# A change to a kernel

A Trainium2 kernel in raw Bass for eight cores. Each change is traced through the code before it is run; then its result is given, and at the end why.

## The inputs

From the reference program:

~~~python
kernel_name = 'mk_sandwich_d1_jaxref_1024_01be95'
def setup_inputs(seed: int = 0):
    np.random.seed(seed)
    _w = jnp.asarray
    def _L0_attn_setup():
        import jax, jax.numpy as jnp
        import numpy as np
        key = jax.random.key(seed)
        k1, k2, k3 = jax.random.split(key, 3)
        N, S, D = (8, 2048, 1024)
        x = jax.random.normal(k1, (N, S, D), dtype=jnp.float32)
        std = np.sqrt(2.0 / D).astype(np.float32)
        w_lhs = jax.random.normal(k2, (1, 1, D), dtype=jnp.float32) * std
        w_rhs = jax.random.normal(k3, (1, 1, D), dtype=jnp.float32) * std
        return {'x': x, 'w_lhs': w_lhs, 'w_rhs': w_rhs}
    _L0_attn_in = _L0_attn_setup()
    def _L0_ffn_setup():
        import jax, jax.numpy as jnp
        import numpy as np
        N_EXPERTS = 8
        TOP_K = 2
        D_MODEL = 1024
        HIDDEN = 4096
        ROUTED_H = 1024
        BATCH, SEQ = (2, 4096)
        key = jax.random.key(seed)
        ks = jax.random.split(key, 8)
        std = 0.02
        return {'x': jax.random.normal(ks[0], (BATCH, SEQ, D_MODEL), dtype=jnp.float32), 'w12': std * jax.random.normal(ks[1], (N_EXPERTS, 2 * ROUTED_H, D_MODEL), dtype=jnp.float32), 'w3': std * jax.random.normal(ks[2], (N_EXPERTS, D_MODEL, ROUTED_H), dtype=jnp.float32), 'shared_w1': std * jax.random.normal(ks[3], (HIDDEN, D_MODEL), dtype=jnp.float32), 'shared_w2': std * jax.random.normal(ks[4], (HIDDEN, D_MODEL), dtype=jnp.float32), 'shared_w3': std * jax.random.normal(ks[5], (D_MODEL, HIDDEN), dtype=jnp.float32), 'router_w': std * jax.random.normal(ks[6], (N_EXPERTS, D_MODEL), dtype=jnp.float32), 'expert_bias': jnp.zeros((N_EXPERTS,), dtype=jnp.float32)}
    _L0_ffn_in = _L0_ffn_setup()
    _d = {
        "L0_attn_x": _L0_attn_in["x"],
        "L0_attn_w_lhs": _L0_attn_in["w_lhs"],
        "L0_attn_w_rhs": _L0_attn_in["w_rhs"],
        "L0_ffn_w12": _L0_ffn_in["w12"],
        "L0_ffn_w3": _L0_ffn_in["w3"],
        "L0_ffn_shared_w1": _L0_ffn_in["shared_w1"],
        "L0_ffn_shared_w2": _L0_ffn_in["shared_w2"],
        "L0_ffn_shared_w3": _L0_ffn_in["shared_w3"],
        "L0_ffn_router_w": _L0_ffn_in["router_w"],
        "L0_ffn_expert_bias": _L0_ffn_in["expert_bias"],
    }
    _x0 = _d["L0_attn_x"]
    _d["L0_attn_x"] = jax.random.normal(jax.random.fold_in(jax.random.key(seed), 1), (8, 2048, 1024), dtype=_x0.dtype)
    del _x0
    return _d
~~~

## The kernel

This version passes the check below. Parts that the changes do not touch are left out, as marked.

~~~python
import numpy as np
import concourse.bass as bass
import concourse.mybir as mybir
from concourse.bass_utils import run_bass_kernel_spmd
F32 = mybir.dt.float32
BF16 = mybir.dt.bfloat16
I32 = mybir.dt.int32
U32 = mybir.dt.uint32
AX = mybir.AxisListType.X
ALU = mybir.AluOpType
ACT = mybir.ActivationFunctionType
P = 128
D = 1024
NCD = D // P
H_SH = 4096
NEXP = 8
RH = 1024
EPS = 1e-5
KB = 1024
NT = 16
T = NT * P
S_PIECES = [3, 3, 3, 3, 3, 3, 3, 3, 3, 3, 2]
UNITS = [[(u, u % 2)] for u in range(9)] + [[(9, 1), (10, 2)]]
NSU = len(UNITS)
assert sum(S_PIECES) * P == H_SH
DG = D + 2 * NEXP
NB = 16
XS_STRIDE = NB + 1
XS_BLOCKS = NEXP * XS_STRIDE + 2
YS_BLOCKS = 40
NR = 4
NCST = 2 * NR * NEXP + NB + 1 + NEXP
def _act_table_idx(nc, set_name):
    from concourse.hw_specs import get_activation_tables
    for idx, name in enumerate(get_activation_tables(nc.m.arch).keys()):
        if name == set_name:
            return idx
    raise KeyError(set_name)
def build_program():
    QB = 512
    NQB = T // QB
    QT_PER_B = QB // P
    nc = bass.Bass("TRN2", target_bir_lowering=False, dynamic_dma_scratch_size=8 * KB)
    x_d = nc.dram_tensor("x", [T, D], F32, kind="ExternalInput").ap()
    wl_d = nc.dram_tensor("wl", [P, NCD], F32, kind="ExternalInput").ap()
    wr_d = nc.dram_tensor("wr", [P, NCD], F32, kind="ExternalInput").ap()
    ws_d = [nc.dram_tensor(f"ws{u}", [P, n * 3 * KB], F32, kind="ExternalInput").ap()
            for u, n in enumerate(S_PIECES)]
    we_d = nc.dram_tensor("we", [2 * NEXP, P, 12 * KB], F32, kind="ExternalInput").ap()
    rwt_d = nc.dram_tensor("rwt", [P, NCD * NEXP], F32, kind="ExternalInput").ap()
    cst_d = nc.dram_tensor("cst", [P, 3 * P + NCST], F32, kind="ExternalInput").ap()
    x2s_d = nc.dram_tensor("x2s", [T, D], F32, kind="Internal").ap()
    xs_d = nc.dram_tensor("xs", [XS_BLOCKS * P, DG // 2], I32, kind="Internal").ap()
    ys_d = nc.dram_tensor("ys", [YS_BLOCKS * P, D], F32, kind="Internal").ap()
    out_d = nc.dram_tensor("out", [T, D], F32, kind="ExternalOutput").ap()
    ARENA_B = 215 * KB
    _arena = nc.alloc_sbuf_tensor("arena0", [P, ARENA_B], mybir.dt.uint8)
    SB_BASE = nc.lookup_mloc(_arena).addr
    def sb_at(name, shape, dtype, off):
        fb = int(np.prod(shape[1:])) * mybir.dt.size(dtype)
        assert 0 <= off and off + fb <= ARENA_B, (name, off)
        return nc.alloc_sbuf_tensor_at(name, shape, dtype, offset=SB_BASE + off)
    a_fm = sb_at("afm", [P, NCD, T], BF16, 0)
    n1_fm = sb_at("n1fm", [P, NCD, T], BF16, 32 * KB)
    n1_tm = [sb_at(f"n1tm{i}", [P, D], BF16, (68 + 2 * i) * KB) for i in range(NT)]
    P_T = [sb_at(f"pt{b}", [P, NT, QB], BF16, (100 + 16 * b) * KB) for b in range(NQB)]
# ... lines 67 to 90 left out
    def sb_ffn(name, shape, dtype):
        o = ffn_off[0]
        ffn_off[0] += (int(np.prod(shape[1:])) * mybir.dt.size(dtype) + 63) // 64 * 64
        return sb_at(name, shape, dtype, o)
    xT = sb_ffn("xT", [P, NCD, P], BF16)
    xst = sb_ffn("xst", [P, DG], BF16)
    G = sb_ffn("G", [P, D], BF16)
    GT = sb_ffn("GT", [P, NCD, P], BF16)
# ... lines 99 to 101 left out
    SG = [[sb_ffn(f"SG{b}_{j}", [P, 512], BF16) for j in range(5)] for b in range(2)]
# ... lines 103 to 110 left out
    def sb_seq(name, shape, dtype):
        nonlocal pp
        t = sb_at(name, shape, dtype, pp)
        fb = int(np.prod(shape[1:])) * mybir.dt.size(dtype)
        pp += (fb + 63) // 64 * 64
        return t
# ... lines 117 to 130 left out
    RC = NR * NEXP
# ... lines 132 to 137 left out
    M = sb_seq("M", [P, RC], BF16)
# ... lines 139 to 159 left out
    class Ps:
        def __init__(self):
            self.gs = []
        def alloc(self, name, shape, dtype=F32):
            g = nc.psum_tensor(name, shape, dtype)
            h = g.__enter__()
            self.gs.append(g)
            return h
        def close(self):
            for g in reversed(self.gs):
                g.__exit__(None, None, None)
            self.gs = []
# ... lines 172 to 196 left out
    def mksem(name):
        g = nc.semaphore(name)
        h = g.__enter__()
        sem_guards.append(g)
        return h
# ... lines 202 to 208 left out
    S = {n: mksem(n) for n in names}
    cnt = {n: 0 for n in names}
    _sem_name = {id(S[n]): n for n in names}
    def inc(s, n=1):
        cnt[_sem_name[id(s)]] += n
        return cnt[_sem_name[id(s)]]
    def cur(s):
        return cnt[_sem_name[id(s)]]
    ops = {"sync": [], "gpsimd": [], "tensor": [], "scalar": [], "vector": []}
    def E(eng, fn, drain=False):
        ops[eng].append((fn, drain))
    def W(eng, s, v):
        E(eng, lambda e, s=s, v=v: e.wait_ge(s, v))
    def dma(eng, out_ap, in_ap, s):
        v = inc(s, 16)
        E(eng, lambda e, o=out_ap, i=in_ap, ss=s: e.dma_start(out=o, in_=i).then_inc(ss, 16))
        return v
# ... lines 226 to 230 left out
    TBL_LNEXP = _act_table_idx(nc, "natural_log_exp_and_others")
    TBL_SIG = _act_table_idx(nc, "sigmoid_and_others")
    TBL_SILU = _act_table_idx(nc, "silu_and_others")
    def load_table(idx):
        E("scalar", lambda e, idx=idx: e.add_instruction(
            mybir.InstLoadActFuncSet(name=nc.get_next_instruction_name(),
                                     act_func_set_id=idx, ins=[], outs=[])))
    load_table(TBL_LNEXP)
    waited = {}
    def wt(eng, tok):
        if tok is None:
            return
        if tok[0] == "dec":
            E(eng, lambda e: e.wait_ge(S[tok[1]], tok[2]).then_inc(S[tok[1]], -tok[2]))
        elif tok[0] == "peek":
            W(eng, S[tok[1]], tok[2])
        elif waited.get((eng, tok[0]), 0) < tok[1]:
            waited[(eng, tok[0])] = tok[1]
            W(eng, S[tok[0]], tok[1])
    def put(eng, fn, sem, drain=False):
        v = inc(S[sem])
        E(eng, lambda e: fn(e).then_inc(S[sem], 1), drain)
        return (sem, v)
    def give(eng, fn, sem):
        E(eng, lambda e: fn(e).then_inc(S[sem], 1))
    def credit(eng, sem, n=1):
        E(eng, lambda e: e.sem_inc(S[sem], n))
    def mm(out, lhsT, rhs, start, stop):
        return lambda e: e.matmul(out, lhsT, rhs, start=start, stop=stop, skip_group_check=True)
    def load(eng, out, in_, sem):
        return (sem, dma(eng, out, in_, S[sem]))
    def load_s_piece(p):
        n, sl = S_PIECES[p], slot_of[p]
        dma("gpsimd", s_all[sl, n][:, 0:2 * n, :],
            ws_d[p][:, 0:n * 2 * KB].rearrange("p (a b) -> p a b", b=KB), S[f"ws{sl}"])
        dma("gpsimd", s_all[sl, n][:, 2 * n:3 * n, :],
            ws_d[p][:, n * 2 * KB:n * 3 * KB].rearrange("p (a b) -> p a b", b=KB), S[f"ws{sl}"])
        s_loaded[p] = (f"ws{sl}", cur(S[f"ws{sl}"]))
    def load_e_half(k, h):
        for q in range(3):
            dma("gpsimd", e_all[h][:, 4 * q:4 * q + 4, :],
                we_d[2 * k + h, :, 4 * q * KB:(4 * q + 4) * KB].rearrange("p (a b) -> p a b", b=KB),
                S[f"we{h}"])
        e_loaded[(k, h)] = (f"we{h}", cur(S[f"we{h}"]))
# ... lines 275 to 277 left out
    def V(fn, drain=True):
        E("vector", fn, drain)
    NXB = len(x_r)
    x_free, x_tok = {}, {}
    def x_load(n, buf):
        wt("sync", x_free.get(buf))
        x_tok[n] = load("sync", x_r[buf][:], x_tiled[n % NT], f"xl{buf}")
# ... lines 285 to 304 left out
    def moments(src, i, mv_):
        b = i % 2
        V(lambda e: e.bn_stats(bns[b][:, 0:6], src[:, 0:512]), False)
        V(lambda e: e.bn_stats(bns[b][:, 6:12], src[:, 512:1024]))
        V(lambda e: e.bn_aggr(mv_[:, 2 * i:2 * i + 2], bns[b][:]))
    def rsqrt(i, r_, ve_, tok):
        wt("gpsimd", tok)
        return put("gpsimd", lambda e: e.tensor_tensor(r_[:, i:i + 1], ve_[:, i:i + 1], mhalf[:], ALU.pow), "pool")
# ... lines 313 to 318 left out
    def tile(i):
        return slice(i * P, (i + 1) * P)
    def ln1_stats(i):
        wt("vector", x_tok[i])
        moments(x_r[i % NXB], i, mv1)
        t = put("vector", lambda e: e.tensor_scalar(
            ve1[:, i:i + 1], mv1[:, 2 * i + 1:2 * i + 2], float(EPS), None, ALU.add), "dve")
        r1_tok[i] = rsqrt(i, r1, ve1, t)
        if i == 1:
            wt("vector", w_tok)
            V(lambda e: e.tensor_mul(wprod[:], wlv[:], wrv[:]))
    def ln1_apply(i):
        wt("vector", r1_tok[i])
        t = put("vector", lambda e: e.tensor_scalar(
            nm1[:, i:i + 1], mv1[:, 2 * i:2 * i + 1], r1[:, i:i + 1], -1.0, ALU.mult, ALU.mult), "dve")
        wt("scalar", x_tok[i])
        wt("scalar", t)
        n1_tok[i] = x_free[i % NXB] = put("scalar", lambda e: e.activation(
            n1_tm[i][:], x_r[i % NXB][:], ACT.Identity, bias=nm1[:, i:i + 1], scale=r1[:, i:i + 1]), "act")
        if i + NXB < NT:
            x_load(i + NXB, i % NXB)
    def ln1_T(i):
        wt("tensor", n1_tok[i])
        wt("tensor", n1f_tok.get(i - 2))
        wt("tensor", tp_free.get(i % 2))
        for c in range(NCD):
            f = lambda e, c=c: e.transpose(tp[i % 2][:, c, :], n1_tm[i][:, c * P:(c + 1) * P], idnb[:])
            if c == NCD - 1:
                tp_tok[i] = put("tensor", f, "pe")
            else:
                E("tensor", f)
    def ln1_fm(i):
        wt("scalar", tp_tok[i])
        n1f_tok[i] = put("scalar", lambda e: e.activation(n1_fm[:, :, tile(i)], tp[i % 2][:], ACT.Copy), "act")
    def ln1_a(i):
        wt("vector", n1f_tok[i])
        af_tok[i] = put("vector", lambda e: e.tensor_tensor(
            a_fm[:, :, tile(i)], n1_fm[:, :, tile(i)],
            wprod[:].rearrange("p (c o) -> p c o", o=1).to_broadcast([P, NCD, P]), ALU.mult), "dve")
        wt("gpsimd", af_tok[i])
        wt("gpsimd", brow_tok.get(i - 2))
        sq_tok[i] = put("gpsimd", lambda e: e.tensor_tensor(
            sq[i % 2][:], a_fm[:, :, tile(i)], a_fm[:, :, tile(i)], ALU.mult), "pool")
# ... lines 362 to 383 left out
    def bound_columns(blk, o):
        wt("tensor", negb_tok[blk])
        wt("tensor", n1f_tok[QT_PER_B * blk + QT_PER_B])
        for s in range(QT_PER_B):
            f = mm(negp[o][:, s:s + 1], negb_row[0:1, tile(QT_PER_B * blk + s)], onesb[0:1, 0:1], True, True)
            if s == QT_PER_B - 1:
                t = put("tensor", f, "pe")
            else:
                E("tensor", f)
        wt("vector", t)
        negc_tok[blk] = tp_free[o] = put("vector", lambda e: e.tensor_copy(
            negc[:, QT_PER_B * blk:QT_PER_B * (blk + 1)], negp[o]), "dve")
    negc_tok, mir_tok, mir_free, te_free, begun = {}, {}, {}, [None], []
    def scores(b, it):
# ... lines 398 to 404 left out
        for c in range(NCD):
            f = mm(stp[k][:], a_fm[:, c, tile(it)], n1_fm[:, c, q], c == 0, twice and c == NCD - 1)
            if twice and c == NCD - 1:
                mm_s[0] = put("tensor", f, "pe")
            else:
# ... lines 410 to 414 left out
    def exp_first(b, it, k, n, twice, tok):
        wt("scalar", tok)
        if not twice:
            exp_tok[b] = stp_free[k] = put("scalar", lambda e: e.activation(
                P_T[b][:, it, :], stp[k][:], ACT.Exp), "act")
            return None
        wt("scalar", negc_tok[it // QT_PER_B])
        wt("scalar", mir_free.get(n % 4))
        return put("scalar", lambda e: e.activation(
            mir[n % 4][:], stp[k][:], ACT.Exp, bias=negc[:, it:it + 1]), "act")
# ... lines 425 to 444 left out
    def exp_second(bounds):
        for b, it, k, t in bounds:
            wt("scalar", t)
            exp_tok[b] = stp_free[k] = put("scalar", lambda e, b=b, it=it, k=k: e.activation(
                P_T[b][:, it, :], stp[k][:], ACT.Exp), "act")
    def mirror(copies):
        for b, it, h, t in copies:
            wt("vector", copies[-1][3])
            mir_tok[it // QT_PER_B] = te_free[0] = put("vector", lambda e, b=b, it=it, h=h: e.tensor_copy(
                P_T[it // QT_PER_B][:, QT_PER_B * b:QT_PER_B * (b + 1), (it % QT_PER_B) * P:(it % QT_PER_B + 1) * P],
                te[:, h, :].rearrange("p (j q) -> p j q", q=P)), "dve")
    ready = []
    half = []
    for s in range(NT + 3):
# ... lines 459 to 477 left out
        for _ in range(2):
            if ready:
                scores(*ready.pop(0))
        if i >= 0 and i % QT_PER_B == QT_PER_B - 1 and i < NT - 1:
            bound_columns(i // QT_PER_B, s % 2)
        if s == NT - 1:
            wt("sync", z_tok)
            for z in range(NEXP * XS_STRIDE, XS_BLOCKS):
                dma("sync", xs_z[:, z], zrow[:], S["s_z"])
            for z in range(24, YS_BLOCKS):
                dma("sync", ys_z[:, z], zrow[:, 0:512].bitcast(F32).rearrange("p (a d) -> p a d", a=1).to_broadcast([P, 2, 512]),
                    S["s_z"])
    bounds, copies = turn(half)
    exp_second(bounds)
    mirror(copies)
    half = [(g, exp_first(*g)) for g in begun]
    begun.clear()
    while half or ready:
        if ready:
            scores(*ready.pop(0))
        for g in half:
            bounds, copies = turn([g])
            exp_second(bounds)
            mirror(copies)
        half = [(g, exp_first(*g)) for g in begun]
        begun.clear()
    z_done = ("s_z", cur(S["s_z"]))
    av_tok, den_tok, y_free, ry_tok, r2_tok, x2_tok, n2a_tok, tp2_tok, n2_tok, logit_tok = (
        {}, {}, {}, {}, {}, {}, {}, {}, {}, {})
    def av(g):
        b, s = g // QT_PER_B, g % QT_PER_B
        o = g % 2
        wt("tensor", exp_tok[b if g == 0 else NQB - 1])
        wt("tensor", mir_tok.get(b if g == 0 else NQB - 2))
        wt("tensor", y_free.get(g - 2))
        wt("tensor", brow_free[NQB - 1])
        for it in range(NT):
            p = P_T[b][:, it, s * P:(s + 1) * P]
            for h in range(2):
                E("tensor", mm(avp[o][:, h * 512:(h + 1) * 512], p, n1_tm[it][:, h * 512:(h + 1) * 512],
                               it == 0, it == NT - 1))
            f = mm(denp[o][:], p, onesb[:, 0:1], it == 0, it == NT - 1)
            if it == NT - 1:
                av_tok[g] = put("tensor", f, "pe")
            else:
                E("tensor", f)
    def y1(g):
        o = g % 2
        s = slice(g, g + 1)
        wt("vector", av_tok[g])
        V(lambda e: e.tensor_copy(den[:, s], denp[o][:]), False)
        moments(avp[o], g, mvy)
        V(lambda e: e.scalar_tensor_tensor(d2y[:, s], den[:, s], float(EPS), den[:, s], ALU.mult, ALU.mult))
        t = put("vector", lambda e: e.tensor_add(vey[:, s], d2y[:, s], mvy[:, 2 * g + 1:2 * g + 2]), "dve")
        ry_tok[g] = rsqrt(g, ry, vey, t)
    def y2(g):
        o = g % 2
        s = slice(g, g + 1)
        wt("vector", x_tok[NT + g])
        wt("vector", x2_tok.get(g - 2))
        wt("vector", n2a_tok.get(g - 2))
        wt("vector", ry_tok[g])
        y_free[g] = x_free[g % 4] = put("vector", lambda e: e.scalar_tensor_tensor(
            x2t[o][:], avp[o][:], ry[:, s], x_r[g % 4][:], ALU.mult, ALU.add), "dve")
        V(lambda e: e.tensor_scalar(
            shift[:, s], mvy[:, 2 * g:2 * g + 1], ry[:, s], -1.0, ALU.mult, ALU.mult))
        moments(x2t[o], g, mv2)
        t = put("vector", lambda e: e.tensor_scalar(
            ve2[:, s], mv2[:, 2 * g + 1:2 * g + 2], float(EPS), None, ALU.add), "dve")
        r2_tok[g] = rsqrt(g, r2, ve2, t)
        wt("sync", y_free[g])
        x2_tok[g] = load("sync", x2s_tiled[g], x2t[o][:], f"x2{o}")
        if g + 4 < NT:
            x_load(NT + g + 4, g % 4)
    def n2a(g):
        o = g % 2
        s = slice(g, g + 1)
        wt("vector", r2_tok[g])
        t = put("vector", lambda e: e.tensor_scalar(
            nm2[:, s], mv2[:, 2 * g:2 * g + 1], r2[:, s], -1.0, ALU.mult, ALU.mult), "dve")
        wt("scalar", t)
        buf = g % NB2
        wt("scalar", buf_free.get(buf))
        n2a_tok[g] = put("scalar", lambda e: e.activation(
            n2tm[buf][:, 0:D], x2t[o][:], ACT.Identity, bias=nm2[:, s], scale=r2[:, s]), "act")
    def n2t(g):
        wt("tensor", n2a_tok[g])
        wt("tensor", n2_tok.get(g - 1))
        for c in range(NCD):
            f = lambda e, c=c: e.transpose(tp2[:, c, :], n2tm[g % NB2][:, c * P:(c + 1) * P], idnb[:])
            if c == NCD - 1:
                tp2_tok[g] = put("tensor", f, "pe")
            else:
                E("tensor", f)
        wt("vector", tp2_tok[g])
        n2_tok[g] = put("vector", lambda e: e.tensor_copy(n2_t[:, :, tile(g)], tp2[:]), "dve")
    def logits(g):
        wt("tensor", n2_tok[g])
        wt("tensor", pos_free.get(g // NR - 1))
        for c in range(NCD):
            f = mm(logit[:, (g % NR) * NEXP:(g % NR + 1) * NEXP], n2_fm[c][:, tile(g)], rwt_sb[:, c, :], c == 0, c == NCD - 1)
            if c == NCD - 1:
                logit_tok[g] = put("tensor", f, "pe")
            else:
                E("tensor", f)
    pos_free, pos_tok, idx_tok, sct, buf_free, M_tok = {}, {}, {}, {}, {}, {}
    RPOS = 128
    def e3(t, n=NEXP):
        return t[:].rearrange("p (i e) -> p i e", e=n)
    def over(t, n):
        return t[:].rearrange("p (o e) -> p o e", o=1).to_broadcast([P, n, NEXP])
    def route_a(q):
        wt("scalar", logit_tok[NR * q + NR - 1])
        wt("scalar", idx_tok.get(q - 1))
        t = put("scalar", lambda e: e.activation(sc[:], logit[:, 0:RC], ACT.Sigmoid), "act")
        wt("vector", t)
        wt("vector", c_tok)
        V(lambda e: e.tensor_add(vsc[:], sc[:], biasr))
        for i in range(NR):
            s = slice(i * NEXP, (i + 1) * NEXP)
            E("vector", lambda e, s=s: e.max(mx8[:, s], vsc[:, s]), i == NR - 1)
        for i in range(NR):
            s = slice(i * NEXP, (i + 1) * NEXP)
            E("vector", lambda e, s=s: e.max_index(ix8[:, s], mx8[:, s], vsc[:, s]), i == NR - 1)
        V(lambda e: e.tensor_copy(ixf[:], ix8[:]))
        for k, Ek in enumerate((E1, E2)):
            best = e3(ixf)[:, :, k:k + 1]
            V(lambda e, Ek=Ek, best=best: e.tensor_tensor(
                e3(Ek), iotaE.rearrange("p (i e) -> p i e", e=NEXP), best.to_broadcast([P, NR, NEXP]), ALU.is_equal),
              k == 1)
        M_tok[q] = put("vector", lambda e: e.tensor_add(M[:], E1[:], E2[:]), "dve", drain=True)
        for i in range(NR):
            s = slice(i * NEXP, (i + 1) * NEXP)
            E("vector", lambda e, i=i, s=s: e.tensor_mul(
                n2tm[(NR * q + i) % NB2][:, D:DG].bitcast(F32), M[:, s], sc[:, s]))
        for k in range(2):
            E("vector", lambda e, k=k: e.tensor_copy(eF[k][:, NR * q:NR * q + NR],
                                                     e3(ixf)[:, :, k:k + 1].rearrange("p i o -> p (i o)")), k == 1)
    def ranks(q):
        wt("tensor", M_tok[q])
        E("tensor", mm(logit[:, RPOS:RPOS + RC], ltri[:], M[:], True, False))
        for i in range(NR):
            n = NR - i
            f = mm(logit[:, RPOS + (i + 1) * NEXP:RPOS + (NR + 1) * NEXP].rearrange("p (i e) -> p i e", e=NEXP),
                   onesb[:], M[:, i * NEXP:(i + 1) * NEXP].rearrange("p (o e) -> p o e", o=1).to_broadcast([P, n, NEXP]),
                   False, i == NR - 1)
            if i == NR - 1:
                pos_tok[q] = put("tensor", f, "pe")
            else:
                E("tensor", f)
    def route_b(q):
        cols = slice(NR * q, NR * q + NR)
        wt("vector", pos_tok[q])
        V(lambda e: e.tensor_tensor(
            e3(tmp), logit[:, RPOS:RPOS + RC].rearrange("p (i e) -> p i e", e=NEXP), over(base, NR), ALU.add))
        pos_free[q] = put("vector", lambda e: e.tensor_add(
            base[:], base[:], logit[:, RPOS + RC:RPOS + RC + NEXP]), "dve")
        for k, Ek in enumerate((E1, E2)):
            V(lambda e, Ek=Ek: e.tensor_mul(prod[:], Ek[:], tmp[:]))
            V(lambda e, k=k: e.reduce_sum(slot[k][:, cols], e3(prod), axis=AX))
            idx_tok[q] = put("vector", lambda e, k=k: e.tensor_copy(idx[k][:, cols], slot[k][:, cols]), "dve")
    def scatter(i):
        b = i % NB2
        wt("gpsimd", idx_tok[i // NR])
        wt("gpsimd", n2a_tok[i])
        wt("gpsimd", z_done)
        for k in range(2):
            v = inc(S[f"sct{b}"], 16)
            E("gpsimd", lambda e, k=k: e.indirect_dma_start(
                out=xs_d[:, :], out_offset=bass.IndirectOffsetOnAxis(ap=idx[k][:, i:i + 1], axis=0),
                in_=n2tm[b][:].bitcast(I32), in_offset=None).then_inc(S[f"sct{b}"], 16))
        sct[i] = buf_free[b] = (f"sct{b}", v)
    for g in range(4):
        x_load(NT + g, g)
    wt("gpsimd", mm_s[0])
    load_s_piece(0)
    wt("vector", z_done)
    wt("scalar", z_done)
    load_table(TBL_SIG)
    for g in range(NT):
        av(g)
        y1(g)
        if g >= 1:
            n2a(g - 1)
        if g >= 6 and (g - 6) % NR == 0:
            for i in range(g - 6, g - 6 + NR):
                logits(i)
        if g >= 2:
            n2t(g - 2)
        y2(g)
        q, s = divmod(g - 6, NR)
        if q >= 0 and s == 0:
            route_a(q)
        if q >= 0 and s == 1:
            ranks(q)
        if q >= 0 and s == 2:
            route_b(q)
        if g >= 8:
            scatter(g - 8)
    load_table(TBL_SILU)
    def n2_turn(g):
        if g == NT - 2:
            n2a(NT - 1)
        n2t(g)
        if g == NT - 1:
            for i in range(NT - NR, NT):
                logits(i)
    wt("gpsimd", av_tok[NT - 1])
    load_e_half(0, 0)
    BT, BX = 2, 3
    pair_free = [y_free[NT - 2], y_free[NT - 1]]
    bank_free = [None] * 4
    grp = [0]
    bank_i = [0]
    banks = [0, 1]
    SG_free = [None, None]
    nblk = [0]
    state = {}
    e_done = {}
    rel = []
    hooks = []
    post = {"u": None}
    def p1(u, tb, j, mid=None):
        pr = grp[0] % 2
        grp[0] += 1
        piece, sl, jl = tiles_of[u][j]
        n = S_PIECES[piece]
        b = nblk[0] % 2
        wt("tensor", s_loaded[piece])
        wt("tensor", pair_free[pr])
        wt("tensor", n2_tok.get(4 * tb + 3))
        q = slice(tb * 512, (tb + 1) * 512)
        w = s_w12[sl, n]
        toks = []
        for k in range(2):
            for c in range(NCD):
                f = mm(hp[pr][k][:], w[:, jl, k, c, :], n2_fm[c][:, q], c == 0, c == NCD - 1)
                if c == NCD - 1:
                    toks.append(put("tensor", f, "pe"))
                else:
                    E("tensor", f)
            if k == 0:
                for r in rel:
                    r(toks[0])
                rel.clear()
                wt("scalar", toks[0])
                ta = put("scalar", lambda e: e.activation(sg[pr][:], hp[pr][0][:], ACT.Silu), "act")
                for r in rel_act:
                    r(ta)
                rel_act.clear()
                if mid is not None:
                    mid()
        wt("vector", ta)
        wt("vector", toks[1])
        wt("vector", SG_free[b])
        tv = put("vector", lambda e: e.tensor_mul(SG[b][j][:], sg[pr][:], hp[pr][1][:]), "dve")
        pair_free[pr] = tv
        last_p1[0] = toks[1]
        if hooks:
            hooks.pop(0)()
        return tv
    rel_act = []
    def then(*fs):
        def f():
            for g, a in fs:
                g(*a)
        return f
    add_tok = {}
    last_p1 = [None]
    def p2(u, tb, b, ready):
        tiles = tiles_of[u]
        wt("tensor", ready)
        for tt in range(4):
            ti = tb * 4 + tt
            for h in range(2):
                k = banks[bank_i[0] % len(banks)]
                bank_i[0] += 1
                wt("tensor", bank_free[k])
                for j, (piece, sl, jl) in enumerate(tiles):
                    w = s_w3[sl, S_PIECES[piece]]
                    f = mm(ob[k][:], SG[b][j][:, tt * P:(tt + 1) * P], w[:, jl, h * 512:(h + 1) * 512],
                           j == 0, j == len(tiles) - 1)
                    if j == len(tiles) - 1:
                        t = put("tensor", f, "pe")
                    else:
                        E("tensor", f)
                a = acc[ti][:, h * 512:(h + 1) * 512]
                if u == 0:
                    wt("scalar", t)
                    if ti == NT - 1:
                        wt("scalar", x2_tok[NT - 2])
                    bank_free[k] = put("scalar", lambda e, a=a, k=k: e.activation(a, ob[k][:], ACT.Copy), "act")
                else:
                    wt("vector", t)
                    if u == 1:
                        wt("vector", add_tok[(0, ti)])
                    if u == NEXP:
                        wt("vector", ya_tok[ti])
                    if u == NEXP + 1:
                        wt("vector", yk_tok[ti])
                    bank_free[k] = put("vector", lambda e, a=a, k=k: e.tensor_add(a, a, ob[k][:]), "dve")
                add_tok[(u, ti)] = bank_free[k]
            if u == NSU - 1 and tb == 3:
                final_stage(tt)()
        if u == NSU - 1 and tb < 3:
            i = 4 * tb
            hooks.extend([then((act_sum, (i,)), (dve_stats, (i + 1,))),
                          then((act_square, (i,)), (act_sum, (i + 2,))),
                          then((act_root, (i,)), (act_square, (i + 2,)), (final_out, (i + 1,))),
                          then((dve_stats, (i + 3,)), (act_root, (i + 2,)), (final_out, (i,))),
                          then((final_out, (i + 2,)), (final_out, (i + 3,)))])
        SG_free[b] = t
        return t
    regs = {}
    for eng, et in (("tensor", nc.tensor), ("scalar", nc.scalar), ("vector", nc.vector), ("sync", nc.sync)):
        regs[eng] = nc.alloc_register(et.engine, f"turns_{eng}")
    def load_regs(eng, turns):
        wt(eng, state["tab"])
        E(eng, lambda e: e.reg_load(regs[eng], turns))
    def loop(eng, body):
        keep = ops[eng]
        ops[eng] = inner = []
        reg = {}
        body(lambda: reg["i"])
        ops[eng] = keep
        n = regs[eng]
        def f(e):
            with e.If_ne(n, 0):
                with e.Fori(0, n) as i:
                    i.min_val, i.max_val = 0, 38
                    reg["i"] = i
                    for fn, dr in inner:
                        fn(e)
                        if dr:
                            e.drain()
        E(eng, f)
    def e_h(half, which):
        for c in range(NCD):
            f = mm(hp[half][which][:], xT[:, c, :], e_w12[half][:, which, c, :], c == 0, c == NCD - 1)
            if c == NCD - 1:
                give("tensor", f, f"cr_h{which + 1}{'ab'[half]}")
            else:
                E("tensor", f)
    def e_T():
        wt("tensor", ("dec", "cr_hb", 1))
        for j in range(NCD):
            f = lambda e, j=j: e.transpose(tps[:, j, :], G[:, j * P:(j + 1) * P], idnb[:])
            if j == NCD - 1:
                give("tensor", f, "cr_tp")
            else:
                E("tensor", f)
    def e_X():
        wt("tensor", ("dec", "cr_xl", 16))
        for c in range(NCD):
            f = lambda e, c=c: e.transpose(xps[:, c, :], xst[:, c * P:(c + 1) * P], idnb[:])
            if c == NCD - 1:
                give("tensor", f, "cr_xp")
            else:
                E("tensor", f)
    def e_S2():
        wt("tensor", ("dec", "cr_gt", 1))
        wt("tensor", ("dec", "cr_of", 1))
        for h in range(2):
            for j in range(NCD):
                f = mm(ob[h][:], GT[:, j, :], e_w3[j // 4][:, j % 4, h * 512:(h + 1) * 512],
                       j == 0, j == NCD - 1)
                if j == NCD - 1:
                    give("tensor", f, "cr_o")
                else:
                    E("tensor", f)
    def act_h(half):
        wt("scalar", ("dec", f"cr_h1{'ab'[half]}", 1))
        give("scalar", lambda e: e.activation(sg[half][:], hp[half][0][:], ACT.Silu), f"cr_s{'ab'[half]}")
    def act_out():
        wt("scalar", ("dec", "cr_o", 1))
        wt("scalar", ("dec", "cr_ys", 16))
        give("scalar", lambda e: e.activation(ysb[:, 0:512], ob[0][:], ACT.Copy), "cr_y")
        wt("scalar", ("dec", "cr_o", 1))
        give("scalar", lambda e: e.activation(ysb[:, 512:1024], ob[1][:], ACT.Copy), "cr_y")
    def dve_h(half, k):
        ab = "ab"[half]
        wt("vector", ("dec", f"cr_s{ab}", 1))
        wt("vector", ("dec", f"cr_h2{ab}", 1))
        give("vector", lambda e: e.scalar_tensor_tensor(
            G[:, half * 512:(half + 1) * 512], sg[half][:], gate[:, k:k + 1], hp[half][1][:], ALU.mult, ALU.mult),
             f"cr_h{ab}")
    def dve_T():
        wt("vector", ("dec", "cr_tp", 1))
        give("vector", lambda e: e.tensor_copy(GT[:], tps[:]), "cr_gt")
    def dve_gate():
        V(lambda e: e.drain(), False)
        V(lambda e: e.tensor_copy(gate[:], xst[:, D:DG].bitcast(F32)))
        credit("vector", "cr_xf")
    def dve_X():
        wt("vector", ("dec", "cr_xp", 1))
        dve_gate()
        give("vector", lambda e: e.tensor_copy(xT[:], xps[:]), "cr_xT")
    def dve_h_behind_X(half, k):
        wt("vector", ("dec", "cr_xp", 1))
        give("vector", lambda e: e.tensor_copy(xT[:], xps[:]), "cr_xT")
        dve_h(half, k)
        dve_gate()
    def expert(k, pending):
        for eng in ("tensor", "scalar", "vector"):
            load_regs(eng, more_i[0:1, k:k + 1])
        wt("tensor", e_loaded[(k, 0)])
        wt("tensor", ("dec", "cr_xT", 1))
        wt("tensor", pair_free[0])
        e_h(0, 0)
        e_h(0, 1)
        act_h(0)
        dve_h(0, k)
        if pending is not None:
            pending()
        wt("tensor", e_loaded[(k, 1)])
        wt("tensor", pair_free[1])
        e_h(1, 0)
        e_h(1, 1)
        act_h(1)
        wt("tensor", bank_free[BX])
        e_X()
        dve_h_behind_X(1, k)
        for b in (BT, 0, 1):
            wt("tensor", bank_free[b])
        credit("tensor", "cr_of")
        def pe_turn(i):
            wt("tensor", ("dec", "cr_xT", 1))
            wt("tensor", ("dec", "cr_ha", 1))
            e_h(0, 0)
            e_T()
            e_h(0, 1)
            e_h(1, 0)
            e_h(1, 1)
            e_X()
            e_S2()
        def act_turn(i):
            act_h(0)
            act_h(1)
            act_out()
        def dve_turn(i):
            dve_T()
            dve_h(0, k)
            dve_h(1, k)
            dve_X()
        loop("tensor", pe_turn)
        loop("scalar", act_turn)
        loop("vector", dve_turn)
        pair_free[0], pair_free[1] = ("dec", "cr_ha", 1), None
        bank_free[0], bank_free[1] = ("dec", "cr_of", 1), None
        bank_free[BT], bank_free[BX] = None, ("peek", "cr_xT", 1)
        grp[0] = 0
        bank_i[0] = 0
    def expert_mid():
        e_T()
        dve_T()
    def expert_end(k):
        e_S2()
        act_out()
        rel.append(lambda t: e_done.__setitem__(k, t))
        rel_act.append(lambda t: e_done.__setitem__((k, "act"), t))
    def r_last():
        load_table(TBL_SIG)
        route_a(NT // NR - 1)
        load_table(TBL_SILU)
        credit("scalar", "cr_ys", 16)
    def r_blocks():
        bank_free[BT] = pos_free[NT // NR - 1]
        bank_free[BX] = n2_tok[NT - 1]
        V(lambda e: e.drain(), False)
        V(lambda e: e.tensor_sub(cnt8[:], base[:], base0))
        V(lambda e: e.tensor_tensor(
            rprod[:].rearrange("p (e k) -> p e k", k=NB),
            cnt8[:].rearrange("p (e o) -> p e o", o=1).to_broadcast([P, NEXP, NB]),
            thr.rearrange("p (o k) -> p o k", o=1).to_broadcast([P, NEXP, NB]), ALU.is_gt))
        V(lambda e: e.reduce_sum(nb8[:], rprod[:].rearrange("p (e k) -> p e k", k=NB), axis=AX))
        V(lambda e: e.tensor_scalar(nb8[:], nb8[:], 1.0, None, ALU.max), False)
        V(lambda e: e.memset(one8[:], 1.0))
        V(lambda e: e.tensor_tensor_scan(inc8[:], one8[:], nb8[:], 0.0, ALU.mult, ALU.add), False)
        V(lambda e: e.tensor_scalar(gap_i[:], nb8[:], -1.0, float(XS_STRIDE), ALU.mult, ALU.add))
        V(lambda e: e.tensor_scalar(more_i[:], nb8[:], 1.0, None, ALU.subtract))
        V(lambda e: e.tensor_sub(st8[:], inc8[:], nb8[:]), False)
        V(lambda e: e.tensor_copy(ge_i[:], inc8[:]))
        V(lambda e: e.memset(zrows[:], 0))
        state["tab"] = put("vector", lambda e: e.tensor_scalar(
            idz[:], base[:], pidx, None, ALU.add), "dve", drain=True)
    def r_out():
        V(lambda e: e.scalar_tensor_tensor(delta[:], st8[:], float(P), base0, ALU.mult, ALU.subtract))
        for k in range(2):
            V(lambda e, k=k: e.tensor_tensor(
                e3(rhot), iotaE[:, 0:NEXP].rearrange("p (o e) -> p o e", o=1).to_broadcast([P, NT, NEXP]),
                eF[k][:].rearrange("p (i o) -> p i o", o=1).to_broadcast([P, NT, NEXP]), ALU.is_equal))
            V(lambda e: e.tensor_tensor(e3(rprod), e3(rhot), over(delta, NT), ALU.mult))
            V(lambda e: e.reduce_sum(vpe[:], e3(rprod), axis=AX))
            V(lambda e, k=k: e.tensor_add(ysl[k][:], vpe[:], slot[k][:]))
        for k, op in enumerate((ALU.min, ALU.max)):
            state["idy"] = put("vector", lambda e, k=k, op=op: e.tensor_tensor(
                idy[k][:], ysl[0][:], ysl[1][:], op), "dve")
    def blocks_begin():
        for b in buf_free:
            wt("sync", buf_free[b])
        wt("sync", state["zeros"])
        load_regs("sync", ge_i[0:1, NEXP - 1:NEXP])
        ends = [nc.alloc_register(nc.sync.engine, f"end{k}") for k in range(NEXP)]
        gaps = [nc.alloc_register(nc.sync.engine, f"gap{k}") for k in range(NEXP)]
        row, past = (nc.alloc_register(nc.sync.engine, n) for n in ("row", "past"))
        for k in range(NEXP):
            E("sync", lambda e, k=k: e.reg_load(ends[k], ge_i[0:1, k:k + 1]))
            E("sync", lambda e, k=k: e.reg_load(gaps[k], gap_i[0:1, k:k + 1]))
        def place(e):
            e.reg_mov(row, ahead)
            for k in range(NEXP):
                e.reg_alu(past, ahead, ends[k], op=ALU.is_ge)
                e.reg_alu(past, past, gaps[k], op=ALU.mult)
                e.reg_add(row, row, past)
        def rows(e):
            r = e.snap(row, min_val=0, max_val=XS_BLOCKS - 1)
            e.dma_start(out=xst[:].bitcast(I32), in_=xs_d[bass.ts(r, P), :]).then_inc(S["cr_xl"], 16)
        ahead = nc.alloc_register(nc.sync.engine, "ahead")
        E("sync", lambda e: e.dma_start(out=xst[:].bitcast(I32), in_=xs_d[0:P, :]).then_inc(S["cr_xl"], 16))
        E("sync", lambda e: e.reg_mov(ahead, 1))
        E("sync", place)
        wt("sync", ("dec", "cr_xf", 1))
        E("sync", rows)
        def sp_turn(i):
            E("sync", lambda e: e.reg_add(ahead, ahead, 1))
            E("sync", place)
            wt("sync", ("dec", "cr_xf", 1))
            E("sync", rows)
            wt("sync", ("dec", "cr_y", 2))
            credit("sync", "cr_of")
            E("sync", lambda e: e.dma_start(out=ys_d[bass.ts(i(), P), :], in_=ysb[:]).then_inc(S["cr_ys"], 16))
        loop("sync", sp_turn)
    def zeros():
        wt("gpsimd", state["tab"])
        for k in range(NEXP):
            v = inc(S["s_zr"], 16)
            E("gpsimd", lambda e, k=k: e.indirect_dma_start(
                out=xs_d[:, :], out_offset=bass.IndirectOffsetOnAxis(ap=idz[:, k:k + 1], axis=0),
                in_=zrows[:], in_offset=None).then_inc(S["s_zr"], 16))
        state["zeros"] = ("s_zr", v)
    def s1_load():
        load_e_half(0, 1)
        for b in buf_free:
            wt("gpsimd", buf_free[b])
        load_s_piece(1)
    def all_banks():
        banks[:] = [0, 1, 2, 3]
    hooks += [then((n2_turn, (NT - 2,)), (route_b, (2,)), (scatter, (8,))),
              then((n2_turn, (NT - 1,)), (scatter, (9,))),
              then((r_last, ()), (scatter, (10,))),
              then((ranks, (3,)), (scatter, (11,))),
              then((route_b, (3,)), (r_blocks, ()), (scatter, (12,)), (all_banks, ())),
              then((scatter, (13,)), (scatter, (14,)), (scatter, (15,)), (zeros, ()), (blocks_begin, ()), (s1_load, ())),
              r_out]
    ya_tok, yk_tok = {}, {}
    def gather(i, k):
        s = f"{'ya' if k == 0 else 'yk'}{i % 4}"
        v = inc(S[s], 16)
        E("gpsimd", lambda e: e.indirect_dma_start(
            out=acc[i][:], out_offset=None, in_=ys_d[:, :],
            in_offset=bass.IndirectOffsetOnAxis(ap=idy[k][:, i:i + 1], axis=0),
            compute_op=ALU.add).then_inc(S[s], 16))
        return (s, v)
    def gather_lower(i):
        if i == 0:
            wt("gpsimd", state["idy"])
            wt("gpsimd", state["ys"])
        wt("gpsimd", add_tok[(NEXP - 1, i)])
        wt("gpsimd", ya_tok.get(i - 4))
        ya_tok[i] = gather(i, 0)
    def gather_upper(i):
        if i == 0:
            wt("gpsimd", e_done[(NEXP - 1, "act")])
            wt("gpsimd", ("peek", "cr_ys", 16))
            wt("gpsimd", e_done[NEXP - 1])
        wt("gpsimd", add_tok[(NEXP, i)])
        wt("gpsimd", yk_tok.get(i - 4))
        yk_tok[i] = gather(i, 1)
    def root(i, t):
        wt("gpsimd", t)
        state[("rstd", i)] = put("gpsimd", lambda e: e.tensor_tensor(
            rstd[:, i:i + 1], vpe[:, i:i + 1], mhalf[:], ALU.pow), "pool")
    def dve_stats(i):
        b = i % 2
        a = acc[i]
        V(lambda e: e.drain(), False)
        V(lambda e: e.bn_stats(bnst[b][:, 0:6], a[:, 0:512]), False)
        V(lambda e: e.bn_stats(bnst[b][:, 6:12], a[:, 512:1024]))
        V(lambda e: e.bn_aggr(mv[:, 2 * i:2 * i + 2], bnst[b][:]))
        V(lambda e: e.tensor_scalar(nmr[:, i:i + 1], mv[:, 2 * i:2 * i + 1], -1.0, None, ALU.mult), False)
        root(i, put("vector", lambda e: e.tensor_scalar(
            vpe[:, i:i + 1], mv[:, 2 * i + 1:2 * i + 2], float(EPS), None, ALU.add), "dve", drain=True))
    def act_sum(i):
        wt("scalar", add_tok[(NSU - 1, i)])
        state[("sum", i)] = put("scalar", lambda e: e.activation(
            ysb[:], acc[i][:], ACT.Identity, accum_out=sums[:, i:i + 1]), "act", drain=True)
    def act_square(i):
        wt("vector", state[("sum", i)])
        t = put("vector", lambda e: e.tensor_scalar(
            nmr[:, i:i + 1], sums[:, i:i + 1], -1.0 / D, None, ALU.mult), "dve", drain=True)
        wt("scalar", t)
        state[("sq", i)] = put("scalar", lambda e: e.activation(
            ysb[:], acc[i][:], ACT.Square, bias=nmr[:, i:i + 1], accum_out=sqs[:, i:i + 1]), "act", drain=True)
    def act_root(i):
        wt("vector", state[("sq", i)])
        root(i, put("vector", lambda e: e.tensor_scalar(
            vpe[:, i:i + 1], sqs[:, i:i + 1], 1.0 / D, float(EPS), ALU.mult, ALU.add), "dve"))
    def final_stage(tt):
        i = NT - 4
        left = hooks.pop(0) if hooks else then()
        return [then((act_sum, (i,)), (left, ())),
                then((act_sum, (i + 1,)), (left, ()), (act_square, (i,))),
                then((act_square, (i + 1,)), (dve_stats, (i + 2,)), (act_root, (i,))),
                then((dve_stats, (i + 3,)), (act_root, (i + 1,)),
                     *[(final_out, (k,)) for k in range(i, NT)])][tt]
    def x2_load(i):
        if i < NX2:
            wt("sync", e_done[NEXP - 1])
        wt("sync", state.get(("add", i - NX2)))
        state[("x2", i)] = load("sync", x2r[i % NX2][:], x2s_tiled[i, :, :], f"xr{i % NX2}")
    def final_out(i):
        b = i % 4
        wt("vector", state[("rstd", i)])
        t = put("vector", lambda e: e.scalar_tensor_tensor(
            nmr[:, i:i + 1], nmr[:, i:i + 1], rstd[:, i:i + 1], shift[:, i:i + 1], ALU.mult, ALU.add), "dve")
        wt("scalar", t)
        wt("scalar", state.get(("out", i - 4)))
        t = put("scalar", lambda e: e.activation(osb[b][:], acc[i][:], ACT.Identity,
                                                 bias=nmr[:, i:i + 1], scale=rstd[:, i:i + 1]), "act")
        eng, sem = ("vector", "dve") if i == NT - 1 else ("gpsimd", "pool")
        wt(eng, t)
        wt(eng, state[("x2", i)])
        state[("add", i)] = put(eng, lambda e: e.tensor_tensor(
            osb[b][:], osb[b][:], x2r[i % NX2][:], ALU.add), sem)
        wt("sync", state[("add", i)])
        state[("out", i)] = load("sync", out_tiled[i, :, :], osb[b][:], f"os{b}")
        if i + NX2 < NT:
            x2_load(i + NX2)
    pending = None
    for u in range(NSU):
        nt = len(tiles_of[u])
        for tb in range(4):
            b = nblk[0] % 2
            for j in range(nt):
                k = u - 1 if j == 0 and tb == 0 and 1 <= u <= NEXP else None
                before_e0 = u == 0 and tb == 3 and j == nt - 1
                if before_e0:
                    wt("tensor", bank_free[BX])
                    e_X()
                tok = p1(u, tb, j, None if k is None else expert_mid)
                if before_e0:
                    dve_X()
                if k is not None:
                    expert_end(k)
                    if k + 1 < NEXP:
                        state["next_e"] = k + 1
                elif state.get("next_e") is not None:
                    k = state.pop("next_e")
                    wt("gpsimd", e_done[k - 1])
                    load_e_half(k, 0)
                    load_e_half(k, 1)
                    load_s_piece(u + 1)
                if j == min(1, tb) and pending is not None:
                    pending()
                    pending = None
                    if u == NEXP - 1 and tb == 1:
                        wt("scalar", ("dec", "cr_ys", 16))
                        credit("scalar", "cr_ys", 16)
                        state["ys"] = put("scalar", lambda e: e.activation(one1[:], one1[:], ACT.Copy), "act")
                    if u == NEXP - 1 and tb > 0:
                        for i in range(4 * tb - 4, 4 * tb):
                            gather_lower(i)
                    if u == NEXP and tb > 0:
                        for i in range(4 * tb - 4, 4 * tb):
                            gather_upper(i)
                if u == NEXP and tb == 0 and j == 1:
                    wt("gpsimd", e_done[NEXP - 1])
                    load_s_piece(10)
            def pend(u=u, tb=tb, b=b, tok=tok):
                t = p2(u, tb, b, tok)
                if tb == 3 and u == NEXP - 1:
                    wt("gpsimd", t)
                    load_s_piece(9)
                    for i in range(12, 16):
                        gather_lower(i)
                if tb == 3 and u == NEXP:
                    for i in range(12, 16):
                        gather_upper(i)
                    for i in range(NX2):
                        x2_load(i)
            pending = pend
            nblk[0] += 1
        if u < NEXP:
            expert(u, pending)
            pending = None
    pending()
    for i in range(NT - 4, NT):
        wt("sync", state[("out", i)])
    with nc.Block() as block:
        def emit(eng, name):
            for f, dr in ops[name]:
                f(eng)
                if dr:
                    eng.drain()
        @block.sync
        def _(eng):
            emit(eng, "sync")
        @block.gpsimd
        def _(eng):
            emit(eng, "gpsimd")
        @block.tensor
        def _(eng):
            emit(eng, "tensor")
        @block.scalar
        def _(eng):
            emit(eng, "scalar")
        @block.vector
        def _(eng):
            emit(eng, "vector")
    for g in reversed(sem_guards):
        g.__exit__(None, None, None)
    return nc
def _tiles(w12, w3, n):
    a = w12.reshape(2, n, P, NCD, P).transpose(4, 1, 0, 3, 2).reshape(P, n * 2 * D)
    b = w3.T.reshape(n, P, D).transpose(1, 0, 2).reshape(P, n * D)
    return np.ascontiguousarray(np.concatenate([a, b], axis=1))
def _prep_inputs(L0_attn_x, L0_attn_w_lhs, L0_attn_w_rhs, L0_ffn_w12, L0_ffn_w3,
                 L0_ffn_shared_w1, L0_ffn_shared_w2, L0_ffn_shared_w3,
# ... lines 1206 to 1227 left out
    bias = np.tile(f(L0_ffn_expert_bias).reshape(1, NEXP), (P, NR))
    ones = np.ones((P, P), np.float32)
    iota = np.tile(np.arange(NEXP, dtype=np.float32), (P, NR))
    thr = np.tile(np.arange(NB, dtype=np.float32) * P, (P, 1))
    pidx = np.arange(P, dtype=np.float32).reshape(P, 1)
    base = np.tile(np.arange(NEXP, dtype=np.float32) * (XS_STRIDE * P), (P, 1))
# ... lines 1234 to 1240 left out
def kernel(L0_attn_x, L0_attn_w_lhs, L0_attn_w_rhs, L0_ffn_w12, L0_ffn_w3,
           L0_ffn_shared_w1, L0_ffn_shared_w2, L0_ffn_shared_w3,
           L0_ffn_router_w, L0_ffn_expert_bias):
    in_maps = _prep_inputs(L0_attn_x, L0_attn_w_lhs, L0_attn_w_rhs, L0_ffn_w12,
                           L0_ffn_w3, L0_ffn_shared_w1, L0_ffn_shared_w2,
                           L0_ffn_shared_w3, L0_ffn_router_w, L0_ffn_expert_bias)
    nc = build_program()
    res = run_bass_kernel_spmd(nc, in_maps, core_ids=list(range(len(in_maps))))
    return np.stack([np.asarray(r["out"], dtype=np.float32) for r in res.results])
~~~

## The check

Each version is built for the chip and then run in the instruction-level simulator with its race detector on. The run must end, and the outputs must be finite and agree with the reference within bounds. A version can fail by a data race, a semaphore race, a deadlock, NaN or inf, wrong values, a read of memory that it has not written, or a refusal by the build. The simulator fills memory that was never written with NaN and refuses most reads of bytes that still belong to an earlier tile.

## Change 1, to the kernel above

~~~diff
--- before.py
+++ after.py
@@ -975,7 +975,7 @@
     def blocks_begin():
         for b in buf_free:
             wt("sync", buf_free[b])
-        wt("sync", state["zeros"])
+        wt("sync", state["tab"])
         load_regs("sync", ge_i[0:1, NEXP - 1:NEXP])
         ends = [nc.alloc_register(nc.sync.engine, f"end{k}") for k in range(NEXP)]
         gaps = [nc.alloc_register(nc.sync.engine, f"gap{k}") for k in range(NEXP)]
@@ -1027,7 +1027,7 @@
               then((r_last, ()), (scatter, (10,))),
               then((ranks, (3,)), (scatter, (11,))),
               then((route_b, (3,)), (r_blocks, ()), (scatter, (12,)), (all_banks, ())),
-              then((scatter, (13,)), (scatter, (14,)), (scatter, (15,)), (zeros, ()), (blocks_begin, ()), (s1_load, ())),
+              then((scatter, (13,)), (scatter, (14,)), (scatter, (15,)), (blocks_begin, ()), (s1_load, ())),
               r_out]
     ya_tok, yk_tok = {}, {}
     def gather(i, k):
~~~

### Trace

1. Hunk one, in `blocks_begin`: the sync queue's `wt("sync", state["zeros"])` becomes `wt("sync", state["tab"])`; semaphore `s_zr` is replaced by `dve`. Hunk two: `(zeros, ())` leaves the sixth hook, so eight indirect DMAs of `zrows` into `xs_d` at rows `idz[:, k]`, all counting on `s_zr`, are no longer issued. Buffers involved: `zrows`, `idz`, `xs_d`, later `xst`.

2. Who else uses what `zeros` produced? `state["zeros"]` is set only in `zeros` and read only at the replaced line, so no KeyError arises. `s_zr` has no other printed waiter. `wt("gpsimd", state["tab"])` disappears with it; the gpsimd queue goes on to `s1_load`, which waits on `buf_free`, then to `gather_lower(0)`, which waits on `state["idy"]`, a later `dve` value. No printed gpsimd access relied on the tab wait alone.

3. Is `state["tab"]` set before `blocks_begin` runs? `r_blocks` is in hook five, `blocks_begin` in hook six: yes. The wait covers `ge_i` and `gap_i` for `reg_load`: both are written before the tab instruction, with drains between (`tensor_copy(ge_i...)` drains, then a memset with drain, then `idz`). So the register reads are ordered. The old path reached the same point through gpsimd; the new one is direct.

4. Is the scatter-to-load order kept? `for b in buf_free: wt("sync", buf_free[b])` holds for the last scatter of each buffer on `sct{b}`; the semaphore accumulates, so that covers all 16 tiles. `buf_free` is complete when `blocks_begin` is called, after `scatter(15)`. `E("sync", dma_start xst <- xs_d[0:P])` therefore follows every scatter.

5. What did the zero rows cover? `idz = base + pidx`: after routing, `base[e]` is e*17*128 plus the count of expert e. Rows base[e]..base[e]+127 cover the padding at the end of the expert's last block. Example: count 500 gives rows 500..627; blocks 0..3 cover rows 0..511, so rows 500..511 are read as padding by the fourth block's load.

6. Are those rows written otherwise? The printed early zeroing is `for z in range(NEXP * XS_STRIDE, XS_BLOCKS): dma(... xs_z[:, z], zrow ...)`: NEXP*XS_STRIDE = 136, XS_BLOCKS = 138, so blocks 136 and 137 only. Expert regions 0..135 are not touched by it. Lines 459 to 477 are left out and could in principle zero others; the printed loop at `s == NT - 1` starts at 136, the blocks past every region, and `z_done` takes the total of `s_z`. The ys loop is similarly partial, 24..39. The printed code gives the zeroing of expert tails to `zeros` alone.

7. Are padding rows certain? The counts over eight experts sum to 2*2048 = 4096. All eight would need to be multiples of 128; with random routing about 512 each, tails exist on nearly every core. `nb8` counts thresholds below the count, a ceiling, floored at 1, so a partial block is always loaded.

8. Does the read of unwritten rows matter? `rows` or the first load moves all P rows, so `xst` receives NaN (DRAM `Internal`, never written) in tail rows; the simulator fills unwritten memory with NaN. `xst[:, D:DG]` bitcast becomes `gate`, also NaN. `e_X` transposes through `matmul` against `idnb`: in a plain matmul NaN times 0 would spread over columns, and a transpose at least carries NaN to tail columns of `xT`. Then `e_h` yields NaN in those tokens' rows of `hp`, on through `G`, `GT`, `ysb`.

9. Do the NaN rows reach the output? The row of `ysb` for a tail token is its own; `gather` picks only `idy` rows of real tokens. If the transposes stay clean, final rows would be right. However, the Trainium skill describes a PE transpose as a MATMUL with transpose mode and identity, and does not say whether NaN stays confined. Either way the read itself precedes: the load of `xs_d[0:P...]` touches bytes nobody wrote, and NaN arises on the way in `xT` and `G`.

10. Which report is first? The DMA copies the tail rows, then PE transposes `xst`, and `dve_gate` reads it after that. Uninitialised memory appears as NaN at the DMA read, or as a refusal of unwritten data. The cause is a read of never-written memory; the visible symptom is NaN. No race, hang or build refusal was found: the semaphore counts `cr_xl` and `cr_xf` are unchanged.

11. Forecast: failure, met at the first partial block's load into `xst`, expert 0's last block, on any schedule. Reading unwritten bytes of `xs_d` surfaces as NaN on the way, with an unwritten-read report close behind as the alternative label. Left-out lines that zero the regions would overturn this, but the printed ranges leave no sign of them.

Verdict before the run: it produces NaN or inf (chance of passing: 7 in 100).

### Result

The version read memory that it had not written, or went out of bounds.

~~~text
RuntimeError: Attempt to read data for DRAM tensor xs accessed memory that's partially uninitialized
~~~

## Why change 1 failed

Another version passed the same check. Against the failing version:

~~~diff
--- before.py
+++ after.py
@@ -657,6 +657,9 @@
     for g in range(NT):
         av(g)
         y1(g)
+        if g == NT - 1:
+            wt("gpsimd", av_tok[g])
+            load_e_half(0, 0)
         if g >= 1:
             n2a(g - 1)
         if g >= 6 and (g - 6) % NR == 0:
@@ -670,10 +673,9 @@
             route_a(q)
         if q >= 0 and s == 1:
             ranks(q)
-        if q >= 0 and s == 2:
             route_b(q)
-        if g >= 8:
-            scatter(g - 8)
+        if g >= 7:
+            scatter(g - 7)
     load_table(TBL_SILU)
     def n2_turn(g):
         if g == NT - 2:
@@ -682,8 +684,6 @@
         if g == NT - 1:
             for i in range(NT - NR, NT):
                 logits(i)
-    wt("gpsimd", av_tok[NT - 1])
-    load_e_half(0, 0)
     BT, BX = 2, 3
     pair_free = [y_free[NT - 2], y_free[NT - 1]]
     bank_free = [None] * 4
@@ -975,7 +975,7 @@
     def blocks_begin():
         for b in buf_free:
             wt("sync", buf_free[b])
-        wt("sync", state["tab"])
+        wt("sync", state["zeros"])
         load_regs("sync", ge_i[0:1, NEXP - 1:NEXP])
         ends = [nc.alloc_register(nc.sync.engine, f"end{k}") for k in range(NEXP)]
         gaps = [nc.alloc_register(nc.sync.engine, f"gap{k}") for k in range(NEXP)]
@@ -1022,12 +1022,12 @@
         load_s_piece(1)
     def all_banks():
         banks[:] = [0, 1, 2, 3]
-    hooks += [then((n2_turn, (NT - 2,)), (route_b, (2,)), (scatter, (8,))),
-              then((n2_turn, (NT - 1,)), (scatter, (9,))),
-              then((r_last, ()), (scatter, (10,))),
-              then((ranks, (3,)), (scatter, (11,))),
+    hooks += [then((n2_turn, (NT - 2,)), (scatter, (9,)), (scatter, (10,))),
+              then((n2_turn, (NT - 1,)), (scatter, (11,))),
+              r_last,
+              then((ranks, (NT // NR - 1,))),
               then((route_b, (3,)), (r_blocks, ()), (scatter, (12,)), (all_banks, ())),
-              then((scatter, (13,)), (scatter, (14,)), (scatter, (15,)), (blocks_begin, ()), (s1_load, ())),
+              then((scatter, (13,)), (scatter, (14,)), (scatter, (15,)), (zeros, ()), (blocks_begin, ()), (s1_load, ())),
               r_out]
     ya_tok, yk_tok = {}, {}
     def gather(i, k):
~~~

The simulator's message settles the rule: a DMA read of `xs` that includes bytes no instruction has written is refused.

`scatter` writes only the rows that tokens occupy, but `rows` loads whole 128-row blocks with `xs_d[bass.ts(r, P), :]`. `nb8` rounds each expert's count up to blocks. With 500 rows for an expert, for example, its fourth block holds rows 384 to 511, and rows 500 to 511 belong to no token. Only `zeros` wrote such tails: `idz` is `base[:]` plus `pidx`, so it covers the 128 rows after the last token. The printed early `zrow` loop clears only blocks 136 and 137. With `(zeros, ())` gone, the first partly filled block is refused, likely in `rows`; the message names no instruction.

The repair puts `(zeros, ())` back before `(blocks_begin, ())` and makes sync wait on `state["zeros"]`. The first kernel was protected by the same two lines. This is a cure: the bytes are written and the load is ordered after them.

On a chip the tails would hold old DRAM contents. The gathers are meant to pick only real rows, but whether a stale NaN stays confined in the PE transpose of `e_X` is settled by no page. Harm is unclear and not run.

The trace in hindsight. The cause was found, and steps 5 and 6 decided it: `idz` covers the tails and the printed early loop clears only blocks 136 and 137. The lines left out (459 to 477) were flagged there; the result settles that they do not write the tails.

Step 8, "`xst` receives NaN", step 10, "the visible symptom is NaN", and step 11, "surfaces as NaN on the way", are false, and so is the verdict, "it produces NaN or inf": the read itself was refused as "partially uninitialized".

Step 9, "the load of `xs_d[0:P...]` touches bytes nobody wrote", holds only if expert 0 has fewer than 128 rows. At the 500 of step 5, rows 0 to 127 are all scattered, and the first bad block is 384 to 511.

Step 3, "The old path reached the same point through gpsimd; the new one is direct", overlooks that `load_regs` itself makes sync wait on `state["tab"]` in both versions, so the replacement wait adds nothing.

To carry over. When a change removes a fill of a DRAM buffer, compare the rows the remaining writes cover with the rows that block-rounded loads read, and check that the load still waits on the fill. Expect the simulator to refuse the read itself rather than let NaN travel.
